# A change to a kernel

A Trainium2 kernel in Tile. Each change is traced through the code before it is run; then its result is given, and at the end why.

## The inputs

From the reference program:

~~~python
kernel_name = 'mk_adj_seq_d2_adj_256_3fcf72'
def setup_inputs(seed: int = 0):
    np.random.seed(seed)
    _w = jnp.asarray
    def _rec_inputs():
        import jax
        import jax.numpy as jnp
        _gk = jax.random.key(seed)
        x = -0.0002928 + 1 * jax.random.normal(jax.random.fold_in(_gk, 1), (16, 1024, 256), jnp.float32)
        _w = (1.0 + jnp.arange(1024, dtype=jnp.float32)) ** -0.5
        _w = _w / _w.mean()
        _pij = jnp.clip(0.0078125 * _w[:, None] * _w[None, :], 0.0, 1.0)
        _a = jax.random.uniform(jax.random.fold_in(_gk, 2), (1024, 1024)) < _pij
        _a = jnp.logical_or(_a, jnp.swapaxes(_a, -1, -2))
        _a = jnp.logical_or(_a, jnp.eye(1024, dtype=bool))
        _af = _a.astype(jnp.float32)
        _af = _af * jax.random.uniform(jax.random.fold_in(_gk, 3), (1024, 1024), jnp.float32, 0.05, 5.41998)
        adj = _af
        return x, adj
    x, adj = _rec_inputs()
    def _L0_gnn_setup():
        import jax, jax.numpy as jnp
        import numpy as np
        B, N, D_IN, D_OUT = (4, 4096, 256, 256)
        key = jax.random.key(seed)
        k1, k2, k3, k4, k5 = jax.random.split(key, 5)
        return {'data': jax.random.normal(k1, (B, N, D_IN), dtype=jnp.float32), 'bias1': jax.random.normal(k2, (N, N), dtype=jnp.float32), 'W1': jax.random.normal(k3, (D_OUT, D_IN), dtype=jnp.float32) * (1.0 / np.sqrt(D_IN)), 'W2': jax.random.normal(k4, (D_OUT,), dtype=jnp.float32) * (1.0 / np.sqrt(D_OUT)), 'b2': jax.random.normal(k5, (1,), dtype=jnp.float32) * 0.01, 'bias2': jnp.zeros((D_OUT,), dtype=jnp.float32)}
    _L0_gnn_all = _L0_gnn_setup()
    _L0_gnn_in = {k: v for k, v in _L0_gnn_all.items() if k in ('W1', 'W2', 'b2', 'bias2', )}
    del _L0_gnn_all
    def _L1_gnn_setup():
        import jax, jax.numpy as jnp
        import numpy as np
        B, C, D = (16, 128, 256)
        key = jax.random.key(seed)
        ks = jax.random.split(key, 12)
        s = 0.05
        return {'h_t': jax.random.normal(ks[0], (B, C, D), jnp.float32), 'A_a': jax.random.normal(ks[1], (C, C), jnp.float32) * s, 'A_m': jax.random.normal(ks[2], (C, C), jnp.float32) * s, 'W1': jax.random.normal(ks[3], (2 * D, D), jnp.float32) * s, 'b1': jax.random.normal(ks[4], (D,), jnp.float32) * s, 'W2': jax.random.normal(ks[5], (D, 1), jnp.float32) * s, 'b2': jax.random.normal(ks[6], (1,), jnp.float32) * s, 'Wa': jax.random.normal(ks[7], (D, D), jnp.float32) * s, 'ba': jax.random.normal(ks[8], (D,), jnp.float32) * s, 'Wm': jax.random.normal(ks[9], (D, D), jnp.float32) * s, 'bm': jax.random.normal(ks[10], (D,), jnp.float32) * s, 'beta1': jnp.float32(1.0), 'beta2': jnp.float32(1.0), 'beta3': jnp.float32(1.0)}
    _L1_gnn_all = _L1_gnn_setup()
    _L1_gnn_in = {k: v for k, v in _L1_gnn_all.items() if k in ('W1', 'b1', 'W2', 'b2', 'Wa', 'ba', 'Wm', 'bm', 'beta1', 'beta2', 'beta3', )}
    del _L1_gnn_all
    return {
        "x": x,
        "adj": adj,
        "L0_gnn_W1": _L0_gnn_in["W1"],
        "L0_gnn_W2": _L0_gnn_in["W2"],
        "L0_gnn_b2": _L0_gnn_in["b2"],
        "L0_gnn_bias2": _L0_gnn_in["bias2"],
        "L1_gnn_W1": _L1_gnn_in["W1"],
        "L1_gnn_b1": _L1_gnn_in["b1"],
        "L1_gnn_W2": _L1_gnn_in["W2"],
        "L1_gnn_b2": _L1_gnn_in["b2"],
        "L1_gnn_Wa": _L1_gnn_in["Wa"],
        "L1_gnn_ba": _L1_gnn_in["ba"],
        "L1_gnn_Wm": _L1_gnn_in["Wm"],
        "L1_gnn_bm": _L1_gnn_in["bm"],
        "L1_gnn_beta1": _L1_gnn_in["beta1"],
        "L1_gnn_beta2": _L1_gnn_in["beta2"],
        "L1_gnn_beta3": _L1_gnn_in["beta3"],
    }
~~~

## The kernel

This version passes the check below. Parts that the changes do not touch are left out, as marked.

~~~python
from contextlib import ExitStack
import concourse.bass as bass
import concourse.tile as tile
from concourse import mybir
from concourse.masks import make_identity
from concourse._compat import with_exitstack
F32 = mybir.dt.float32
AF = mybir.ActivationFunctionType
ALU = mybir.AluOpType
AX = mybir.AxisListType
PSUM = bass.MemoryType.PSUM
P = 128
BANK = 512
GRP = 32
SLOPE = 0.01
NEG = -1.0
BIG = 3.0e38
SPAN = 5000.0
GV = 8
G = 4
W = 8
WIDTHS = (8,) * 13 + (7, 6, 5, 4, 3, 3, 2, 1)
TILES = len(WIDTHS)
SLOTS = [(t, s) for t, width in enumerate(WIDTHS) for s in range(width)]
# ... lines 25 to 30 stand in the diff
def dense_layers(
    ctx: ExitStack,
    tc: tile.TileContext,
    x: bass.AP,
    adj: bass.AP,
    g0_W1: bass.AP,
    g0_W2: bass.AP,
    g0_b2: bass.AP,
    g0_bias2: bass.AP,
    g1_W1: bass.AP,
# ... lines 41 to 51 left out
):
    nc = tc.nc
    B, N, D = x.shape
    C = N // P
    H = D // P
    V = N // BANK
    const = ctx.enter_context(tc.tile_pool(name="const", bufs=1))
    xpool = ctx.enter_context(tc.tile_pool(name="xpool", bufs=1))
    ppool = ctx.enter_context(tc.tile_pool(name="ppool", bufs=4, space=PSUM))
    ident = const.tile([P, P], F32, name="ident")
    make_identity(nc, ident)
    ones = const.tile([P, P], F32, name="ones")
# ... lines 64 to 67 left out
    w1_in = const.tile([P, H, D], F32, name="w1_in")
    nc.sync.dma_start(out=w1_in, in_=g0_W1.rearrange("(h p) i -> p h i", p=P))
    nc.scalar.dma_start(out=x_sb, in_=x_view[0])
    def rows(src, name):
        t = const.tile([P, src.shape[0]], F32, name=name)
        nc.gpsimd.dma_start(out=t, in_=src.partition_broadcast(P))
        return t
    w2_bc = rows(g0_W2, "w2_bc")
    b2_0 = rows(g0_b2, "b2_0")
    bias2_bc = rows(g0_bias2, "bias2_bc")
    adj_sb = const.tile([P, C, N], F32, name="adj_sb")
# ... lines 79 to 81 left out
    wuv = const.tile([P, 2 * H, D], F32, name="wuv")
    nc.sync.dma_start(out=wuv, in_=g1_W1.rearrange("(h p) k -> p h k", p=P))
    wa = const.tile([P, H, D], F32, name="wa")
    nc.sync.dma_start(out=wa, in_=g1_Wa.rearrange("(h p) e -> p h e", p=P))
    wm = const.tile([P, H, D], F32, name="wm")
    nc.sync.dma_start(out=wm, in_=g1_Wm.rearrange("(h p) e -> p h e", p=P))
    b1_col = const.tile([P, H, 1], F32, name="b1_col")
    nc.gpsimd.dma_start(out=b1_col, in_=g1_b1.rearrange("(h p o) -> p h o", p=P, o=1))
    band = const.tile([P, H, 2 * GRP - 1], F32, name="band")
    nc.gpsimd.memset(band, 0.0)
    w2_col = const.tile([P, H, 1], F32, name="w2_col")
    nc.gpsimd.dma_start(out=w2_col, in_=g1_W2.rearrange("(h p) o -> p h o", p=P))
    nc.gpsimd.tensor_copy(band[:, :, GRP - 1 : GRP], w2_col)
    b2_1 = rows(g1_b2, "b2_1")
    be1 = rows(beta1, "be1")
    be2 = rows(beta2, "be2")
    be3 = rows(beta3, "be3")
    bz = rows(g1_ba, "ba_bc")
    bm_bc = rows(g1_bm, "bm_bc")
    nc.vector.tensor_scalar(bm_bc, bm_bc, be3, None, ALU.mult)
    nc.vector.scalar_tensor_tensor(bz, bz, be2, bm_bc, ALU.mult, ALU.add)
    nc.vector.tensor_scalar(wa, wa, be2, None, ALU.mult)
    nc.vector.tensor_scalar(wm, wm, be3, None, ALU.mult)
    w1T = const.tile([P, H, D], F32, name="w1T")
    for i in range(H):
# ... lines 107 to 109 left out
        nc.vector.tensor_copy(w1T[:, i, :], pt[:, :D])
    work = ctx.enter_context(tc.tile_pool(name="work", bufs=1))
    soft = ctx.enter_context(tc.tile_pool(name="soft", bufs=2))
    hid = ctx.enter_context(tc.tile_pool(name="hid", bufs=8))
    spool = ctx.enter_context(tc.tile_pool(name="spool", bufs=2, space=PSUM))
# ... lines 115 to 119 left out
    def transposed(src, name, tag):
        t = work.tile([P, H, N], F32, name=name, tag=tag)
# ... lines 122 to 133 left out
    def batch(b, following):
        xT = transposed(x_sb, "xT", "t0")
        xb = work.tile([P, C, D], F32, name="xb", tag="t1")
        for c in range(C):
            nc.gpsimd.tensor_add(xb[:, c, :], x_sb[:, c, :], bias2_bc)
        if following is not None:
            nc.sync.dma_start(out=x_sb, in_=x_view[following])
        feats = work.tile([P, C, D], F32, name="feats", tag="t2")
        f1 = work.tile([P, C], F32, name="f1")
        for c in range(C):
            pf = ppool.tile([P, BANK], F32, tag="ps", name="pf")
            for h in range(H):
                nc.tensor.matmul(
                    pf[:, :D],
                    lhsT=xT[:, h, c * P : (c + 1) * P],
                    rhs=w1T[:, h, :],
# ... lines 150 to 158 left out
        frow = work.tile([P, N], F32, name="frow")
# ... lines 160 to 169 left out
        hn = work.tile([P, C, D], F32, name="hn")
        for c in range(C):
            e = soft.tile([P, N], F32, name="e")
# ... lines 173 to 198 left out
        hT = transposed(hn, "hT", "t0")
        pu = work.tile([P, H, N], F32, name="pu")
        pw = work.tile([P, H, N], F32, name="pw")
        for k in range(H):
            for g in range(V):
                for which in range(2):
                    pp = ppool.tile([P, BANK], F32, tag="ps", name="pp")
                    for h in range(H):
                        nc.tensor.matmul(
                            pp,
                            lhsT=wuv[:, which * H + h, k * P : (k + 1) * P],
                            rhs=hT[:, h, g * BANK : (g + 1) * BANK],
# ... lines 211 to 218 left out
        mT = work.tile([P, H, N], F32, name="mT")
        for h in range(H):
            for g in range(V):
# ... lines 222 to 231 left out
                nc.vector.tensor_tensor(mT[:, h, cols], pm, hT[:, h, cols], ALU.mult)
        sa = work.tile([P, C, N], F32, name="sa")
        for c in range(C):
            ps = spool.tile([P, V, BANK], F32, name="ps_s")
            for r in range(GRP):
                for k in range(H):
                    hs = []
                    for j in range(P // GRP):
                        u = c * P + j * GRP + r
                        hd = hid.tile([P, N], F32, name="hd")
# ... lines 242 to 247 left out
                        hs.append(hd)
# ... lines 249 to 261 left out
        aT = work.tile([P, H, N], F32, name="aT", tag="t1")
# ... lines 263 to 275 left out
        z = work.tile([P, C, D], F32, name="z", tag="t2")
        for c in range(C):
# ... lines 278 to 280 left out
            for t, w in ((mT, wm), (aT, wa)):
# ... lines 282 to 296 left out
class Timetable:
    def __init__(self):
        self.entries = []
        self.now = 0.0
    def at(self, time, emit):
        self.entries.append((time, len(self.entries), emit))
    def matmuls(self, columns, emit):
        self.at(self.now, emit)
        self.now += columns * 4 / 2400
        return self.now
# ... lines 307 to 310 left out
def edge_layers(
    ctx: ExitStack,
# ... lines 313 to 318 left out
    g0_bias2: bass.AP,
# ... lines 320 to 332 left out
):
    nc = tc.nc
    B, N, D = x.shape
    C = N // P
    H = D // P
    NG = B // G
    I32 = mybir.dt.int32
    const = ctx.enter_context(tc.tile_pool(name="const", bufs=1))
    dram = ctx.enter_context(tc.tile_pool(name="dram", bufs=1, space=bass.MemoryType.DRAM))
    p1 = ctx.enter_context(tc.tile_pool(name="p1", bufs=4, space=PSUM))
    p2 = ctx.enter_context(tc.tile_pool(name="p2", bufs=2, space=PSUM))
    ctx.enter_context(tc.manual_schedule())
    ident = const.tile([P, P], F32, name="ident")
    make_identity(nc, ident)
    adj_sb = const.tile([P, C, N], F32, name="adj_sb")
# ... lines 348 to 353 stand in the diff
    list_stack = ExitStack()
    keep = list_stack.enter_context(tc.tile_pool(name="lists", bufs=1, side="right"))
    keys = list_stack.enter_context(tc.tile_pool(name="keys", bufs=2, side="right"))
    held = {}
    def load_x(b):
        held[b] = xs.tile([P, C, D], F32, name="xh")
        nc.sync.dma_start(out=held[b], in_=x_view[b])
    w1_in = keep.tile([P, H, D], F32, name="w1_in")
    nc.sync.dma_start(out=w1_in, in_=g0_W1.rearrange("(h p) i -> p h i", p=P))
    def rows(src, name, pool=const):
        t = pool.tile([P, src.shape[0]], F32, name=name)
        nc.scalar.dma_start(out=t, in_=src.partition_broadcast(P))
        return t
    b2_0 = rows(g0_b2, "b2_0")
    load_x(0)
    for c in range(C):
        nc.sync.dma_start(out=adj_sb[:, c, :], in_=adj_view[:, c, :])
    w2_col0 = const.tile([P, H, 1], F32, name="w2_col0")
    nc.scalar.dma_start(out=w2_col0, in_=g0_W2.rearrange("(h p o) -> p h o", p=P, o=1))
    w2_k = keep.tile([P, H], F32, name="w2_k")
    nc.scalar.dma_start(out=w2_k, in_=g1_W2.rearrange("(h p) o -> p (h o)", p=P))
    b1_k = keep.tile([P, H], F32, name="b1_k")
    nc.scalar.dma_start(out=b1_k, in_=g1_b1.rearrange("(h p) -> p h", p=P))
    uv_in = keep.tile([P, 2, H, D], F32, name="uv_in")
    for i in range(2):
        nc.scalar.dma_start(
# ... lines 380 to 390 stand in the diff
    be3 = rows(beta3, "be3")
    bz = rows(g1_ba, "ba_bc")
    bm_bc = rows(g1_bm, "bm_bc", keep)
    nc.vector.tensor_scalar(bm_bc, bm_bc, be3, None, ALU.mult)
    nc.vector.scalar_tensor_tensor(bz, bz, be2, bm_bc, ALU.mult, ALU.add)
    nc.vector.tensor_scalar(wa, wa, be2, 0.5, ALU.mult, ALU.mult)
    nc.vector.tensor_scalar(wm, wm, be3, None, ALU.mult)
    b2_h = const.tile([P, 1], F32, name="b2_h")
    nc.vector.tensor_scalar(b2_h, b2_1, 0.5, None, ALU.mult)
    b2_s = const.tile([P, 1], F32, name="b2_s")
    nc.vector.tensor_scalar(b2_s, b2_0, SLOPE, None, ALU.mult)
    w2_rep = keep.tile([P, H, P], F32, name="w2_rep")
# ... lines 403 to 410 stand in the diff
            nc.tensor.transpose(pt[:, o * P : (o + 1) * P], w1_in[:, o, i * P : (i + 1) * P], ident)
        nc.vector.tensor_copy(w1T[:, i, :D], pt[:, :D])
        pw = p1.tile([P, BANK], F32, tag="p1", name="pw")
        for o in range(H):
            nc.tensor.matmul(
                pw[:, :P],
                lhsT=w1_in[:, o, i * P : (i + 1) * P],
                rhs=w2_rep[:, o, :],
                start=(o == 0),
                stop=(o == H - 1),
            )
        nc.vector.tensor_copy(wrow[:, i, :], pw[:, :P])
        nc.vector.tensor_copy(w1T[:, i, D : D + 1], pw[:, :1])
    upper = const.tile([P, P], F32, name="upper")
    nc.gpsimd.memset(upper, 1.0)
    nc.gpsimd.affine_select(
        out=upper,
        in_=upper,
        pattern=[[1, P]],
        compare_op=ALU.is_gt,
        fill=0.0,
        base=0,
        channel_multiplier=-1,
    )
# ... lines 435 to 442 stand in the diff
            number, [[P, H]], base=0, channel_multiplier=1, allow_small_or_imprecise_dtypes=True
        )
        across = keep.tile([P, R], F32, name="across")
        nc.gpsimd.iota(
            across, [[1, R]], base=0, channel_multiplier=0, allow_small_or_imprecise_dtypes=True
        )
        up = keep.tile([P, H], F32, name="up")
        nc.vector.tensor_scalar(up, w2_k, 0.0, None, ALU.is_ge)
        ps = p1.tile([P, BANK], F32, tag="p1", name="ps")
# ... lines 452 to 468 left out
        to_place = keep.tile([P, 2, H, R], F32, name="to_place")
# ... lines 470 to 484 left out
        for i in range(2):
# ... lines 486 to 495 left out
            for h in range(H):
                pw = p1.tile([P, BANK], F32, tag="p1", name="pw")
                for k in range(H):
                    nc.tensor.matmul(
                        pw[:, :R],
# ... lines 501 to 505 left out
                nc.scalar.copy(wuv[:, i, h, :], pw[:, :R])
        pw = p1.tile([P, BANK], F32, tag="p1", name="pw")
        for k in range(H):
            nc.tensor.matmul(
                pw[:, :R],
                lhsT=b1_rep[:, k, :],
                rhs=to_place[:, 0, k, :],
                start=(k == 0),
                stop=(k == H - 1),
            )
        nc.vector.tensor_copy(bu, pw[:, :R])
        nc.vector.memset(bu[:, HALF - 1 : HALF], -BIG)
    table_d = dram.tile([TILES * P, W + 1], F32, name="table_d")
    sa_d = [dram.tile([N * N, G], F32, name=f"sa_d{i}") for i in range(NG)]
# ... lines 520 to 531 stand in the diff
    f_least = const.tile([P, C], F32, name="f_least")
    nc.vector.memset(f_least, BIG)
    def edges():
        lists = 1 + C
        most = max(ROUNDS)
        skip = float(1 << 20)
        rev = keep.tile([P, N], F32, name="rev")
        hub = keep.tile([P, N // SEGS], F32, name="hub")
        rev_h = keep.tile([P, N // SEGS], F32, name="rev_h")
        count = keep.tile([P, lists], F32, name="count")
# ... lines 542 to 546 left out
        at = keep.tile([P, lists, most], I32, name="at")
        recs = [keep.tile([P, r, W + 1], F32, name=f"rec{n}") for n, r in enumerate(ROUNDS)]
        def prepare():
            nc.sync.dma_start(
                out=table_d.rearrange("(p t) f -> p (t f)", p=P), in_=zero[:, : TILES * (W + 1)]
            )
            for q in range(SEGS):
                part = slice(q * HUB, (q + 1) * HUB)
                nc.gpsimd.iota(
                    rev_h[part],
                    [[-P, C], [-1, HUB]],
                    base=N - HUB * q,
# ... lines 559 to 565 left out
            for to, pattern, first in (
                (rev, [[-1, N]], N),
# ... lines 568 to 570 left out
            ):
                nc.gpsimd.iota(
                    to,
                    pattern,
                    base=first,
# ... lines 576 to 581 left out
            for n, rounds in enumerate(ROUNDS):
# ... lines 583 to 592 left out
        def counted(n):
            seen = keys.tile([P, N], F32, name="key", tag="key")
# ... lines 595 to 606 left out
        def placed():
# ... lines 608 to 613 left out
            pieces = keep.tile([P, W, lists], F32, name="pieces")
            full = pieces[:, 0, :]
# ... lines 616 to 618 left out
            nc.vector.tensor_tensor(
                pieces[:, 1:, :],
# ... lines 621 to 625 left out
            flat = pieces.rearrange("p k l -> p (k l)")
# ... lines 627 to 644 left out
            nc.vector.tensor_tensor(short, begin[:, 1:, :], pieces[:, 1:, :], ALU.mult)
# ... lines 646 to 648 left out
            some = keep.tile([P, lists], F32, name="some")
# ... lines 650 to 675 left out
        def keyed(n):
            key = keys.tile([P, N], F32, name="key", tag="key")
            if n == 0:
                key = key[:, : N // SEGS]
# ... lines 680 to 687 left out
        def listed(n, r):
# ... lines 689 to 702 left out
            tc.declare_no_dep(dma.ins, group="table", reason="rows of their own")
            tc.add_to_no_dep_group("table", dma.ins)
        tab = keep.tile([P, TILES, W + 1], F32, name="tab")
        def decode():
# ... lines 707 to 710 left out
            nc.vector.tensor_scalar(v, key, -1.0, float(N), ALU.mult, ALU.add)
            nc.vector.tensor_scalar(v, v, float(N - 1), None, ALU.min)
            nc.vector.tensor_copy(idx_v, v)
            flat = keep.tile([P, TILES, W], F32, name="flat")
            nc.vector.scalar_tensor_tensor(
                flat,
                tab[:, :, W].unsqueeze(2).to_broadcast([P, TILES, W]),
                float(N),
# ... lines 719 to 722 left out
            none = keep.tile([P, TILES, W], F32, name="none")
            nc.vector.tensor_scalar(none, key, 0.0, float(2 * N * N), ALU.is_equal, ALU.mult)
            nc.vector.tensor_tensor(flat, flat, none, ALU.add)
            nc.vector.tensor_copy(idx_s, flat)
        prepare()
        sorted_columns()
        for n in range(lists):
            times.at(36.0 + 1.2 * n, lambda n=n: counted(n))
        times.at(50.0, placed)
        time = 66.0
# ... lines 733 to 742 stand in the diff
        for q in range(C):
            nc.tensor.transpose(
                pt[:, q * P : (q + 1) * P], held[b][:, q, h * P : (h + 1) * P], ident
            )
    def keep_turned(b, h):
        if h == 0:
            st["xT"] = work.tile([P, H, N], F32, name="xT")
            nc.scalar.copy(st["xT"][:, h, :], st.pop(("turn", b, h)))
        else:
            nc.vector.tensor_copy(st["xT"][:, h, :], st.pop(("turn", b, h)))
    def add_bias(b):
        nc.vector.tensor_tensor(
            held[b], held[b], bias2_bc.unsqueeze(1).to_broadcast([P, C, D]), ALU.add
        )
    def rows_of_f(b):
        pr = st["pr"] = p2.tile([P, 2 * BANK], F32, tag="p2", name="pr")
        for k in range(2):
            for h in range(H):
                nc.tensor.matmul(
                    pr[:, k * BANK : (k + 1) * BANK],
                    lhsT=wrow[:, h, :],
# ... lines 764 to 767 left out
    def keep_f(b):
        frow = st["frow"] = work.tile([P, N], F32, name="frow")
        nc.scalar.activation(frow, st.pop("pr"), AF.Identity, bias=b2_0)
        gb = st["gb"] = work.tile([P, 1], F32, name="gb")
        nc.vector.tensor_reduce(gb, frow, AX.X, ALU.max)
        nc.vector.tensor_scalar(gb, gb, -SLOPE, b2_s, ALU.mult, ALU.add)
    def features(b, c2):
        pf = st["pf", c2] = p2.tile([P, 2, BANK], F32, tag="p2", name="pf")
        for i in range(2):
            c = 2 * c2 + i
            for h in range(H):
                nc.tensor.matmul(
                    pf[:, i, : D + 1],
                    lhsT=st["xT"][:, h, c * P : (c + 1) * P],
                    rhs=w1T[:, h, :],
# ... lines 783 to 785 left out
    def keep_features(b, c2):
        if c2 == 0:
            st["feats", b] = two.tile([P, C, D + 1], F32, name="feats")
            st["f99"] = work.tile([P, C], F32, name="f99")
# ... lines 790 to 792 left out
        )
        nc.scalar.activation(
            feats[:, 2 * c2 : 2 * c2 + 2, D], pf[:, :, D], AF.Exp, bias=st["gb"], scale=SLOPE
        )
        for i in range(2):
            c = 2 * c2 + i
            nc.scalar.activation(
                feats[:, c, :D], pf[:, i, :D], AF.Copy, scale=feats[:, c, D : D + 1]
            )
        if c2 == C // 2 - 1:
# ... lines 803 to 809 stand in the diff
    def add_adj(b, c):
        e = st["e", b, c]
        top = st["top", b, c] = two.tile([P, 1], F32, name="top")
        nc.vector.tensor_tensor_reduce(
            e, e, adj_sb[:, c, :], -1.0, BIG, ALU.add, ALU.min, accum_out=top
        )
    def exponentials(b, c):
        e = st["e", b, c]
        nc.scalar.activation(e, e, AF.Exp, bias=st.pop(("top", b, c)), scale=-1.0)
    def turn_e(b, c):
# ... lines 820 to 823 left out
    def keep_eT(b, c):
        eT = st["eT", b, c] = two.tile([P, C, P], F32, name="eT")
# ... lines 826 to 837 left out
    def keep_h(b, c):
        pv = st.pop(("pv", b, c))
        inv = two.tile([P, 1], F32, name="inv")
        nc.vector.reciprocal(inv, pv[:, D : D + 1])
        hn = held[b][:, c, :]
        nc.vector.scalar_tensor_tensor(hn, pv[:, :D], inv, hn, ALU.mult, ALU.add)
    def turn_h(b, i):
        ph = st["ph"] = p1.tile([P, H, 2 * P], F32, tag="p1", name="ph")
        for h in range(H):
            for k in range(2):
                nc.tensor.transpose(
                    ph[:, h, k * P : (k + 1) * P],
                    held[b][:, 2 * i + k, h * P : (h + 1) * P],
                    ident,
                )
    def keep_hT(b, i):
        half, at = divmod(2 * i * P, BANK)
        if at == 0:
            st["hT", b, half] = work.tile([P, H, BANK], F32, name=f"hT{half}")
        st["hTi", b, i] = st["hT", b, half][:, :, at : at + 2 * P]
        nc.scalar.copy(st["hTi", b, i], st.pop("ph"))
    def end(b, i, side, k):
        pp = st["pp", side, k] = p1.tile([P, BANK], F32, tag="p1", name=f"pp{side}")
        for h in range(H):
            nc.tensor.matmul(
                pp[:, :R],
                lhsT=st["hTi", b, i][:, h, k * P : (k + 1) * P],
                rhs=wuv[:, side, h, :],
# ... lines 866 to 868 left out
    def keep_end(b, i, side, k):
        if k == 0:
            st["end", side] = two.tile([P, 2, R], F32, name=f"end{side}")
        e, pp = st["end", side], st.pop(("pp", side, k))
        if side == 0:
            nc.vector.tensor_tensor(e[:, k, :], pp[:, :R], bu, ALU.add)
        else:
            nc.scalar.copy(e[:, k, :], pp[:, :R])
        if k == 1:
            g, j = divmod(b, G)
            rows = slice(2 * i * P, (2 * i + 2) * P)
            nc.sync.dma_start(
                out=(pu_d, pw_d)[side][g][rows, j * R : (j + 1) * R].rearrange(
# ... lines 882 to 885 left out
    def weighed(b, i):
        pp = st["pea"] = p1.tile([P, 2, D], F32, tag="p1", name="pea")
        for k in range(2):
            for h in range(H):
                nc.tensor.matmul(
                    pp[:, k, :],
                    lhsT=st["hTi", b, i][:, h, k * P : (k + 1) * P],
                    rhs=wa[:, h, :],
                    start=(h == 0),
                    stop=(h == H - 1),
                )
    def keep_weighed(b, i):
        g, j = divmod(b, G)
        e = two.tile([P, 2, D], F32, name="ea")
        nc.scalar.copy(e, st.pop("pea"))
        nc.sync.dma_start(
            out=ha_d[g][2 * i * P : (2 * i + 2) * P, j * D : (j + 1) * D].rearrange(
                "(c p) k -> p c k", p=P
# ... lines 904 to 909 stand in the diff
        for c in range(C):
            nc.tensor.matmul(
                pm,
                lhsT=held[b][:, c, h * P : (h + 1) * P],
                rhs=adj_sb[:, c, span],
                start=(c == 0),
                stop=(c == C - 1),
# ... lines 917 to 923 stand in the diff
    def product(b, i):
        pz = st["pz", i] = p1.tile([P, 2, D], F32, tag="p1", name="pz")
        for k in range(2):
            at = (2 * i + k) * P % BANK
            for h in range(H):
                nc.tensor.matmul(
                    pz[:, k, :],
                    lhsT=st["mT"][:, h, at : at + P],
                    rhs=wm[:, h, :],
                    start=(h == 0),
                    stop=(h == H - 1),
# ... lines 935 to 941 stand in the diff
        nc.sync.dma_start(
            out=zb_d[g][2 * i * P : (2 * i + 2) * P, j * D : (j + 1) * D].rearrange(
                "(c p) k -> p c k", p=P
# ... lines 945 to 953 stand in the diff
        if s == 0:
            gu = st["gu", t] = pools["gath"].tile([P, G * R], F32, name="gu", bufs=4)
            nc.gpsimd.indirect_dma_start(
                out=gu,
                out_offset=None,
                in_=pu_d[g],
                in_offset=bass.IndirectOffsetOnAxis(ap=key_u[:, t : t + 1], axis=0),
            )
        gv = st["gv", k] = pools["gath"].tile([P, G * R], F32, name="gv", bufs=GV)
# ... lines 963 to 968 left out
    def scatter(g, lg, i, k):
        t, s = SLOTS[k]
        dma = nc.gpsimd.indirect_dma_start(
# ... lines 972 to 975 left out
            bounds_check=N * N - 1,
# ... lines 977 to 980 left out
    def by_batch(tile):
        return tile.rearrange("p (g r) -> p g r", r=R)
    def compare(k, half):
        if k in [0, *PARTS] and half == 0:
            st["lg"] = pools["gath"].tile([P, PARTS[0], G], F32, name="lg", bufs=3)
        cols, op = ((slice(0, HALF), ALU.max), (slice(HALF, R), ALU.min))[half]
        mv = by_batch(st["gv", k])[:, :, cols]
        mu = by_batch(st["gu", SLOTS[k][0]])[:, :, cols]
        nc.vector.tensor_tensor(mv, mv, mu, op)
    def place_of(k):
        part = next(i for i, end in enumerate(PARTS) if k < end)
        return (PARTS[part - 1] if part else 0), PARTS[part]
    def sums(k, js, lg):
        one = by_batch(st["gv", k])
        i = k - place_of(k)[0]
        if len(js) == G:
# ... lines 997 to 1007 left out
    def scores(g, start, pace, on_vector):
        for k in range(len(SLOTS)):
            time = start + k * pace
            def first(k=k):
                for n in range(AHEAD) if k == 0 else ():
                    fetch(g, n)
                if k + AHEAD < len(SLOTS):
                    fetch(g, k + AHEAD)
                for _ in range(min(len(late), 2 if len(late) > PARTS[0] - 4 else 1)):
                    late.pop(0)()
            def last(k=k):
                k0, k1 = place_of(k)
                lg = st["lg", k0]
                nc.vector.tensor_scalar(
                    lg[:, : k1 - k0, :], lg[:, : k1 - k0, :], 1.0, None, ALU.add
                )
                late.extend(lambda i=i: scatter(g, lg, i, k0 + i) for i in range(k1 - k0))
            times.at(time - (12.0 if k == 0 else 0.0), first)
            times.at(time + 0.1, lambda k=k: compare(k, 0))
            times.at(time + 0.9, lambda k=k: compare(k, 1))
            k0, k1 = place_of(k)
            if k == k0:
                times.at(time + 0.2, lambda k0=k0: st.update({("lg", k0): st["lg"]}))
            summed = lambda js, k=k, k0=k0: sums(k, js, st["lg", k0])
            if on_vector(k):
                times.at(time + 1.7, lambda f=summed: f(range(G)))
            else:
                times.at(time + 2.3, lambda f=summed: f((0, 1)))
                times.at(time + 3.8, lambda f=summed: f((2, 3)))
            if k + 1 == k1:
                times.at(time + 4.6, lambda k=k, k0=k0: gates(k, st["lg", k0]))
                times.at(time + 5.2, last)
# ... lines 1040 to 1052 stand in the diff
            in_=sa_d[g].rearrange("(c p v) g -> p c (v g)", p=P, v=N)[
                :, c0 : c0 + C // 2, vc * P * G : (vc + 1) * P * G
            ],
        )
    def weigh_sa(g, vc, half):
        c0 = half * C // 2
        sat = st["sat", g, vc, half]
        a = adj_sb[:, c0 : c0 + C // 2, vc * P : (vc + 1) * P]
        nc.vector.tensor_tensor(
            sat, sat, a.unsqueeze(3).to_broadcast([P, C // 2, P, G]), ALU.mult
        )
# ... lines 1064 to 1082 stand in the diff
        )
    def add_bz(g, vc):
        zg = st["zg", g, vc]
        nc.vector.tensor_tensor(zg, zg, bz.unsqueeze(1).to_broadcast([P, G, D]), ALU.add)
    def store_z(g, vc):
        zg = st.pop(("zg", g, vc))
        nc.vector.tensor_tensor(zg, zg, st["pzg", g, vc], ALU.add)
        nc.sync.dma_start(
            out=out[g * G : (g + 1) * G, vc * P : (vc + 1) * P, :].rearrange("b p k -> p b k"),
            in_=zg,
        )
    def clear(g, k):
        flat = sa_d[g].rearrange("n g -> (n g)").rearrange("(k p z) -> k p z", p=P, z=1024)
        nc.sync.dma_start(out=flat[k], in_=zero)
    pieces = N * N * G // (P * 1024)
# ... lines 1098 to 1108 left out
    def before(b, c, time):
        times.at(time, lambda: logits(b, c))
        times.at(time + 1.4, lambda: add_adj(b, c))
        times.at(time + 4.5, lambda: exponentials(b, c))
# ... lines 1113 to 1121 left out
    def both_ends(b, i):
        for side in range(2):
            for k in range(2):
                time = times.matmuls(2 * R, lambda side=side, k=k: end(b, i, side, k))
                times.at(time + 0.3, lambda side=side, k=k: keep_end(b, i, side, k))
        time = times.matmuls(4 * D, lambda: weighed(b, i))
        times.at(time + 0.3, lambda: keep_weighed(b, i))
    def messages(b, half, h):
        time = times.matmuls(C * BANK, lambda: message(b, half, h))
        times.at(time + 0.3, lambda: keep_message(b, half, h))
    def products(b, *ids):
        for i in ids:
            time = times.matmuls(4 * D, lambda i=i: product(b, i))
            times.at(time + 0.3, lambda i=i: keep_product(b, i))
        return time + 1.0
    times = Timetable()
    made = edges()
    times.now = 14.0
    begin(0)
    times.at(times.now + 3.0, lambda: add_bias(0))
    times.now += 2.0
# ... lines 1143 to 1191 stand in the diff
        both_ends(b, 1)
        transposes(b, 7)
        if b + 1 < B:
            begin(b + 1)
            times.at(times.now + 3.0, lambda b=b: add_bias(b + 1))
        turned_ends(b, 2)
        attention(b, 6)
        both_ends(b, 2)
        if b + 1 < B:
            begin_f(b + 1)
            begin_features(b + 1, 0)
            before(b + 1, 0, times.now + 1.5)
            begin_features(b + 1, 1)
        attention(b, 7)
# ... lines 1206 to 1211 stand in the diff
    times.now += 1.0
    both_ends(B - 1, 3)
    started.append(times.now + 16.0)
    for half in range(2):
        for h in range(H):
            messages(B - 1, half, h)
        times.now += 1.0
        time = products(B - 1, 2 * half, 2 * half + 1)
# ... lines 1220 to 1226 stand in the diff
        lambda: pools.update(gath=ctx.enter_context(tc.tile_pool(name="gath", bufs=1))),
    )
    for g in range(NG - 1):
        scores(g, started[g], (started[g + 1] - started[g]) / len(SLOTS), lambda k: k % 5 in (1, 3))
    def check():
        ends_f = work.tile([P, 2], F32, name="ends_f")
        nc.vector.tensor_reduce(ends_f[:, 0:1], f_most, AX.X, ALU.max)
        nc.vector.tensor_reduce(ends_f[:, 1:2], f_least, AX.X, ALU.min)
        pe = p1.tile([P, BANK], F32, tag="p1", name="pe")
        for i in range(2):
# ... lines 1237 to 1240 left out
                start=True,
                stop=True,
            )
        wide = work.tile([1, 3], F32, name="wide")
        nc.vector.tensor_reduce(wide[:, 0:1], pe[0:1, :P], AX.X, ALU.max)
        nc.vector.tensor_reduce(wide[:, 1:2], pe[0:1, P : 2 * P], AX.X, ALU.min)
        nc.vector.tensor_tensor(wide[:, 2:3], wide[:, 0:1], wide[:, 1:2], ALU.subtract)
        nc.vector.tensor_scalar(wide[:, 2:3], wide[:, 2:3], SPAN, None, ALU.is_gt)
        far = work.tile([1, 1], I32, name="far")
        nc.vector.tensor_tensor(far, wide[:, 2:3], bad[0:1, :], ALU.max)
# ... lines 1251 to 1285 stand in the diff
    nc = tc.nc
    I32 = mybir.dt.int32
    hold = ctx.enter_context(tc.tile_pool(name="hold", bufs=1))
    flag = hold.tile([1, 1], I32, name="flag")
    edge_layers(tc, *args, flag)
    over = nc.values_load(
        flag[0:1, 0:1],
        min_val=0,
        max_val=1,
        skip_runtime_bounds_check_because="it is a comparison's result",
# ... lines 1296 to 1317 left out
def kernel(**inputs):
# ... lines 1319 to 1325 left out
    for name in _INS:
        a = _np.ascontiguousarray(inputs[name])
        arrays[f"in_{name}_dram"] = a
        args.append(nc.dram_tensor(f"in_{name}_dram", a.shape, _mybir.dt.from_np(a.dtype), kind="ExternalInput").ap())
    shape = arrays["in_x_dram"].shape
    args.append(nc.dram_tensor("out_0_dram", shape, _mybir.dt.float32, kind="ExternalOutput").ap())
# ... lines 1332 to 1335 left out
~~~

## The check

Each version is built for the chip and then run in the instruction-level simulator with its race detector on. The run must end, and the outputs must be finite and agree with the reference within bounds. A version can fail by a data race, a semaphore race, a deadlock, NaN or inf, wrong values, a read of memory that it has not written, or a refusal by the build. The simulator fills memory that was never written with NaN and refuses most reads of bytes that still belong to an earlier tile. Tile gives a tile its slot at its first write; tiles of one tag take their slots in the order in which the code first writes them, while other ready work may be reordered; a deadlock over slots is found when the kernel is built. The race detector takes semaphore waits and drains, with what follows from them, as order. Queue order serves between TensorE's matmuls and transposes, except in the row-tile case below; on another engine it does not order a compute instruction's write after an earlier compute instruction's read, whatever the distance. It also counts as data races, when nothing orders them, two engines on one PSUM bank and 32-partition quadrant, reads included; two matmuls from different row tiles of one tiling mode into one bank and quadrant; and two Pool instructions in which different Q7 cores both read or both write the same 16 partitions, the cores being counted from each operand's start partition. A wait on an engine's compute instruction covers its earlier compute instructions. Most reads of SBUF or PSUM bytes last written under another tensor's name are refused, padding included.

## Change 1, to the kernel above

~~~diff
--- before.py
+++ after.py
@@ -25,6 +25,7 @@
 HUB = 32
 SEGS = P // HUB
 ROUNDS = (11, 10, 6, 5, 4, 4, 4, 4, 4)
+LATER = (0, 1, 2, 3)
 HALF = 136
 R = 2 * HALF
 @with_exitstack
@@ -348,6 +349,7 @@
     adj_view = adj.rearrange("(c p) n -> p c n", p=P)
     x_view = x.rearrange("b (c p) d -> b p c d", p=P)
     first_stack = ExitStack()
+    first = first_stack.enter_context(tc.tile_pool(name="first", bufs=1, side="right"))
     xs = first_stack.enter_context(tc.tile_pool(name="xs", bufs=2, side="right"))
     work = first_stack.enter_context(tc.tile_pool(name="work", bufs=1, side="right"))
     two = first_stack.enter_context(tc.tile_pool(name="two", bufs=2, side="right"))
@@ -380,11 +382,11 @@
             out=uv_in[:, i],
             in_=g1_W1[i * D : (i + 1) * D].rearrange("(h p) k -> p h k", p=P),
         )
-    wa = const.tile([P, H, D], F32, name="wa")
+    wa = first.tile([P, H, D], F32, name="wa")
     nc.scalar.dma_start(out=wa, in_=g1_Wa.rearrange("(h p) e -> p h e", p=P))
     wm = const.tile([P, H, D], F32, name="wm")
     nc.scalar.dma_start(out=wm, in_=g1_Wm.rearrange("(h p) e -> p h e", p=P))
-    bias2_bc = rows(g0_bias2, "bias2_bc")
+    bias2_bc = rows(g0_bias2, "bias2_bc", first)
     b2_1 = rows(g1_b2, "b2_1")
     be1 = rows(beta1, "be1")
     be2 = rows(beta2, "be2")
@@ -403,8 +405,8 @@
     nc.vector.memset(w2_rep, 1.0)
     for o in range(H):
         nc.vector.tensor_scalar(w2_rep[:, o, :], w2_rep[:, o, :], w2_col0[:, o, :], None, ALU.mult)
-    w1T = const.tile([P, H, D + 1], F32, name="w1T")
-    wrow = const.tile([P, H, P], F32, name="wrow")
+    w1T = first.tile([P, H, D + 1], F32, name="w1T")
+    wrow = first.tile([P, H, P], F32, name="wrow")
     for i in range(H):
         pt = p1.tile([P, BANK], F32, tag="p1", name="pt")
         for o in range(H):
@@ -435,8 +437,8 @@
     ones = const.tile([P, P], F32, name="ones")
     nc.gpsimd.memset(ones, 1.0)
     many = const.tile([P, 2], F32, name="many")
-    wuv = const.tile([P, 2, H, R], F32, name="wuv")
-    bu = const.tile([P, R], F32, name="bu")
+    wuv = first.tile([P, 2, H, R], F32, name="wuv")
+    bu = first.tile([P, R], F32, name="bu")
     def sorted_columns():
         number = keep.tile([P, H], F32, name="number")
         nc.gpsimd.iota(
@@ -520,12 +522,14 @@
     pu_d = [dram.tile([N, G * R], F32, name=f"pu_d{g}") for g in range(NG)]
     pw_d = [dram.tile([N, G * R], F32, name=f"pw_d{g}") for g in range(NG)]
     ha_d = [dram.tile([N, G * D], F32, name=f"ha_d{g}") for g in range(NG)]
+    h_d = {b: dram.tile([P, C * D], F32, name=f"h_d{b}") for b in LATER}
+    hT_d = {b: dram.tile([P, H * N], F32, name=f"hT_d{b}") for b in LATER}
     zb_d = [dram.tile([N, G * D], F32, name=f"zb_d{g}") for g in range(NG)]
     key_u = const.tile([P, TILES], I32, name="key_u")
     idx_v = const.tile([P, TILES, W], I32, name="idx_v")
     idx_s = const.tile([P, TILES, W], I32, name="idx_s")
     bad = const.tile([P, 1], I32, name="bad")
-    zero = const.tile([P, 1024], F32, name="zero")
+    zero = first.tile([P, 1024], F32, name="zero")
     nc.gpsimd.memset(zero, 0.0)
     f_most = const.tile([P, C], F32, name="f_most")
     nc.vector.memset(f_most, -BIG)
@@ -733,10 +737,11 @@
         for n in range(lists):
             times.at(time, lambda n=n: keyed(n))
             for r in range(ROUNDS[n]):
-                time += 5.5
+                time += 4.4
                 times.at(time, lambda n=n, r=r: listed(n, r))
         times.at(time + 5.0, decode)
         return time + 6.0
+    pools = {"dense": work}
     st = {}
     def turn(b, h):
         pt = st["turn", b, h] = p2.tile([P, 2 * BANK], F32, tag="p2", name="pt2")
@@ -803,7 +808,7 @@
             nc.vector.tensor_tensor(f_most, f_most, f99, ALU.max)
             nc.vector.tensor_tensor(f_least, f_least, f99, ALU.min)
     def logits(b, c):
-        e = st["e", b, c] = two.tile([P, N], F32, name="e")
+        e = st["e", b, c] = two.tile([P, N], F32, name="e", bufs=3)
         nc.scalar.activation(
             e, st["frow"], AF.Relu, bias=st["f99"][:, c : c + 1], scale=1.0 - SLOPE
         )
@@ -904,6 +909,28 @@
             ),
             in_=e,
         )
+    def put_off(b):
+        nc.sync.dma_start(out=h_d[b], in_=held[b].rearrange("p c d -> p (c d)"))
+        for half in range(2):
+            nc.sync.dma_start(
+                out=hT_d[b].rearrange("p (h n) -> p h n", h=H)[
+                    :, :, half * BANK : (half + 1) * BANK
+                ],
+                in_=st["hT", b, half],
+            )
+    def take_up(b):
+        held[b] = pools["late"].tile([P, C, D], F32, name="h_again", bufs=1)
+        nc.sync.dma_start(out=held[b].rearrange("p c d -> p (c d)"), in_=h_d[b])
+        for half in range(2):
+            st["hT", b, half] = pools["late"].tile(
+                [P, H, BANK], F32, name=f"hT_again{half}", bufs=1
+            )
+            nc.sync.dma_start(
+                out=st["hT", b, half],
+                in_=hT_d[b].rearrange("p (h n) -> p h n", h=H)[
+                    :, :, half * BANK : (half + 1) * BANK
+                ],
+            )
     def message(b, half, h):
         span = slice(half * BANK, (half + 1) * BANK)
         pm = st["pm", h] = p1.tile([P, BANK], F32, tag="p1", name="pm")
@@ -917,7 +944,7 @@
             )
     def keep_message(b, half, h):
         if h == 0:
-            st["mT"] = work.tile([P, H, BANK], F32, name="mT")
+            st["mT"] = pools["dense"].tile([P, H, BANK], F32, name="mT", bufs=1)
         nc.vector.tensor_tensor(
             st["mT"][:, h, :], st.pop(("pm", h)), st["hT", b, half][:, h, :], ALU.mult
         )
@@ -935,7 +962,7 @@
                 )
     def keep_product(b, i):
         g, j = divmod(b, G)
-        zb = two.tile([P, 2, D], F32, name="zb")
+        zb = pools["dense"].tile([P, 2, D], F32, name="zb", bufs=2)
         nc.vector.scalar_tensor_tensor(
             zb, held[b][:, 2 * i : 2 * i + 2, :], be1, st.pop(("pz", i)), ALU.mult, ALU.add
         )
@@ -945,9 +972,9 @@
             ),
             in_=zb,
         )
-    pools = {}
     PARTS = [16, 32, 48, 64, 80, 96, 112, 124, 131, len(SLOTS)]
     AHEAD = 6
+    SA = 4
     late = []
     def fetch(g, k):
         t, s = SLOTS[k]
@@ -1040,13 +1067,16 @@
         ended = start + len(SLOTS) * pace + 4.0
         times.at(ended, lambda: [late.pop(0)() for _ in range(len(late))])
         return ended
-    def load_ha(g):
-        st["ha", g] = pools["late"].tile([P, C, G * D], F32, name="ha_g")
-        nc.sync.dma_start(out=st["ha", g], in_=ha_d[g].rearrange("(c p) k -> p c k", p=P))
+    def load_ha(g, half):
+        c0 = half * C // 2
+        ha = st["ha", g, half] = pools["late"].tile([P, C // 2, G * D], F32, name="ha_g", bufs=3)
+        nc.sync.dma_start(
+            out=ha, in_=ha_d[g].rearrange("(c p) k -> p c k", p=P)[:, c0 : c0 + C // 2, :]
+        )
     def load_sa(g, vc, half):
         c0 = half * C // 2
         sat = st["sat", g, vc, half] = pools["late"].tile(
-            [P, C // 2, P, G], F32, name="sat", bufs=3
+            [P, C // 2, P, G], F32, name="sat", bufs=SA
         )
         nc.sync.dma_start(
             out=sat.rearrange("p c v g -> p c (v g)"),
@@ -1064,19 +1094,18 @@
     def gather(g, vc, half):
         if half == 0:
             st["pzg"] = p2.tile([P, G, D], F32, tag="p2", name="pzg")
-        c0 = half * C // 2
         sat = st.pop(("sat", g, vc, half))
         for j in range(G):
             for c in range(C // 2):
                 nc.tensor.matmul(
                     st["pzg"][:, j, :],
                     lhsT=sat[:, c, :, j],
-                    rhs=st["ha", g][:, c0 + c, j * D : (j + 1) * D],
+                    rhs=st["ha", g, half][:, c, j * D : (j + 1) * D],
                     start=(half == 0 and j % 2 == 0 and c == 0),
                     stop=(half == 1 and j % 2 == 1 and c == C // 2 - 1),
                 )
     def load_zb(g, vc):
-        st["zg", g, vc] = pools["late"].tile([P, G, D], F32, name="zg")
+        st["zg", g, vc] = pools["late"].tile([P, G, D], F32, name="zg", bufs=3)
         nc.sync.dma_start(
             out=st["zg", g, vc].rearrange("p g k -> p (g k)"),
             in_=zb_d[g][vc * P : (vc + 1) * P, :],
@@ -1143,49 +1172,51 @@
     begin_f(0)
     for c2 in range(C // 2):
         begin_features(0, c2)
-    before(0, 0, times.now)
-    before(0, 1, times.now + 3.0)
+    for c in range(3):
+        before(0, c, times.now + 3.0 * c)
     times.now += 8.0
     started = []
     for b in range(B):
+        dense = b > 0 and b - 1 not in LATER
         if b:
             turned_ends(b - 1, 3)
         transposes(b, 0)
         if b:
             both_ends(b - 1, 3)
+            if b - 1 in LATER:
+                times.at(times.now, lambda b=b: put_off(b - 1))
             if b % G == 0:
                 started.append(times.now + 16.0)
-        before(b, 2, times.now)
+        before(b, 3, times.now)
         transposes(b, 1)
-        if b:
+        if dense:
             messages(b - 1, 0, 0)
         attention(b, 0)
-        before(b, 3, times.now)
+        before(b, 4, times.now)
         transposes(b, 2)
-        if b:
+        if dense:
             messages(b - 1, 0, 1)
         attention(b, 1)
-        before(b, 4, times.now)
+        before(b, 5, times.now)
         transposes(b, 3)
-        if b:
+        if dense:
             products(b - 1, 0, 1)
         attention(b, 2)
-        if b:
+        if dense:
             messages(b - 1, 1, 0)
-        before(b, 5, times.now)
+        before(b, 6, times.now)
         transposes(b, 4)
-        if b:
+        if dense:
             messages(b - 1, 1, 1)
         attention(b, 3)
-        before(b, 6, times.now)
+        before(b, 7, times.now)
         transposes(b, 5)
-        time = products(b - 1, 2, 3) if b else times.now
+        time = products(b - 1, 2, 3) if dense else times.now
         if b + 1 < B:
             times.at(time, lambda b=b: load_x(b + 1))
         turned_ends(b, 0)
         attention(b, 4)
         both_ends(b, 0)
-        before(b, 7, times.now)
         transposes(b, 6)
         turned_ends(b, 1)
         attention(b, 5)
@@ -1206,6 +1237,7 @@
         if b + 1 < B:
             before(b + 1, 1, times.now + 0.5)
             begin_features(b + 1, 2)
+            before(b + 1, 2, times.now + 2.5)
             begin_features(b + 1, 3)
     times.now += 1.0
     turned_ends(B - 1, 3)
@@ -1220,7 +1252,7 @@
     for g in range(NG):
         for k in range(pieces):
             n = g * pieces + k
-            times.at(45.0 + 370.0 * n / (NG * pieces), lambda g=g, k=k: clear(g, k))
+            times.at(45.0 + 310.0 * n / (NG * pieces), lambda g=g, k=k: clear(g, k))
     times.at(max(made, started[0] - 30.0), list_stack.close)
     times.at(
         max(made, started[0] - 29.0),
@@ -1251,35 +1283,53 @@
         nc.sync.dma_start(out=flag, in_=far)
     def turn_over():
         first_stack.close()
-        pools["late"] = ctx.enter_context(tc.tile_pool(name="late", bufs=2, side="right"))
+        pools["late"] = pools["dense"] = ctx.enter_context(
+            tc.tile_pool(name="late", bufs=2, side="right")
+        )
     times.at(time + 0.5, check)
     times.at(time + 1.0, turn_over)
-    start = started[-1]
-    ended = scores(NG - 1, start, 4.15, lambda k: k % 8 == 7)
-    halves = [(g, vc, half) for g in range(NG) for vc in range(C) for half in range(2)]
+    order = [*range(1, NG - 1), 0, NG - 1]
+    halves = [(g, vc, half) for g in order for vc in range(C) for half in range(2)]
+    last = halves.index((NG - 1, 0, 0))
+    dense = {}
+    for i, b in enumerate(LATER):
+        at = 8 * i
+        dense[at] = lambda b=b: messages(b, 0, 0)
+        dense[at + 1] = lambda b=b: messages(b, 0, 1)
+        dense[at + 2] = lambda b=b: products(b, 0, 1)
+        dense[at + 3] = lambda b=b: messages(b, 1, 0)
+        dense[at + 4] = lambda b=b: messages(b, 1, 1)
+        dense[at + 5] = lambda b=b: products(b, 2, 3)
     lead = time + 2.0
-    n = (NG - 1) * C * 2
-    pace = (ended - lead - 16.0) / n
-    when = [lead + 14.0 + i * pace for i in range(n)] + [
-        ended + 26.0 + i * 7.0 for i in range(len(halves) - n)
-    ]
-    times.at(lead, lambda: load_ha(0))
+    times.now = lead + 14.0
+    when = []
     for i, (g, vc, half) in enumerate(halves):
-        due = lead + 0.1 * i if i < 2 else when[i - 2] + 0.1
+        when.append(times.now)
+        end_of = times.matmuls(2 * C * D, lambda p=(g, vc, half): gather(*p))
+        if half == 0:
+            times.at(when[i] + 0.05, lambda g=g, vc=vc: st.update({("pzg", g, vc): st["pzg"]}))
+        else:
+            times.at(end_of - 3.0, lambda g=g, vc=vc: add_bz(g, vc))
+            times.at(end_of + 0.5, lambda g=g, vc=vc: store_z(g, vc))
+        if i in dense:
+            dense[i]()
+    ended = scores(
+        NG - 1, started[-1], (when[last] - 30.0 - started[-1]) / len(SLOTS), lambda k: k % 8 == 7
+    )
+    for i, b in enumerate(LATER):
+        times.at(lead + 1.0 if i == 0 else when[8 * i - 2] + 2.0, lambda b=b: take_up(b))
+    for n, (g, half) in enumerate((g, half) for g in order for half in range(2)):
+        due = lead + 0.1 * n if n < 3 else when[(n - 3) // 2 * 16 + 14 + (n - 3) % 2] + 0.1
+        times.at(due, lambda g=g, half=half: load_ha(g, half))
+    for i, (g, vc, half) in enumerate(halves):
+        due = lead + 0.15 + 0.1 * i if i < SA else when[i - SA] + 0.1
         if g + 1 == NG:
             due = max(due, ended + 0.1 + 0.01 * i)
         times.at(due, lambda p=(g, vc, half): load_sa(*p))
-        times.at(when[i] - 3.0, lambda p=(g, vc, half): weigh_sa(*p))
-        times.at(when[i], lambda p=(g, vc, half): gather(*p))
+        times.at(when[i] - 5.0, lambda p=(g, vc, half): weigh_sa(*p))
         if half == 0:
-            due = lead + 0.2 * i if i < 4 else when[i - 3] + 7.4
+            due = lead + 0.2 * i + 0.3 if i < 6 else when[i - 4] + 0.7
             times.at(due, lambda g=g, vc=vc: load_zb(g, vc))
-            times.at(due + 4.0, lambda g=g, vc=vc: add_bz(g, vc))
-            if vc == 1 and g + 1 < NG:
-                times.at(when[i] + 0.2, lambda g=g: load_ha(g + 1))
-            times.at(when[i] + 0.05, lambda g=g, vc=vc: st.update({("pzg", g, vc): st["pzg"]}))
-        else:
-            times.at(when[i] + 7.2, lambda g=g, vc=vc: store_z(g, vc))
     times.run()
 @with_exitstack
 def tile_graph_layers(ctx: ExitStack, tc: tile.TileContext, *args):
~~~

### Trace

1. The diff in order.
- `LATER` is added. A pool `first` (bufs=1, right side) goes below `xs` and takes `wa`, `bias2_bc`, `w1T`, `wrow`, `wuv`, `bu` and `zero` from `const`.
- DRAM tiles `h_d` and `hT_d` are added. `listed` pace goes 5.5 to 4.4. `pools` starts earlier with `"dense": work`. `e` gets 3 slots.
- `put_off` and `take_up` are new. `mT` and `zb` come from `pools["dense"]`.
- `ha_g` is halved with 3 slots, `sat` has 4, `zg` has 3.
- The batch loop moves `before` forward by one and skips the dense work of batches 0-3. `clear` spans 310 µs instead of 370.
- The tail runs groups in order 1, 2, 0, 3, with dense work put between gathers.

2. Lifetime of `first`. Does anything read it after `first_stack.close()`? `wa`, `wuv` and `bu` are read by `weighed`, `end` and `keep_end`, last for batch 15 at `both_ends(B - 1, 3)`. `bias2_bc`, `w1T` and `wrow` end with the start of batch 15. `zero` ends with `clear` at or before 355 µs. The dense work in the tail reads `wm`, `be1` and `adj_sb`, which stay in `const`. Right-side closing order is lists, then `two`, `work`, `xs`, `first`: last in, first out. The name `first` inside `scores` and `prepare` is local to each.

3. Space in the tail, in bytes per partition.
- Printed `const` with `hold`: ident 512, adj_sb 32768, wm 2048, bz 1024, upper and ones 1024, key_u 96, idx_v and idx_s 1344, small columns about 416: 39232.
- `gath`: gu 4 × 4352, gv 8 × 4352, lg 3 × 256: 52992.
- `late`: h_again 8192, hT_again 8192, mT 4096, zb 4096, ha_g 3 × 16384 = 49152, sat 4 × 8192 = 32768, zg 3 × 4096 = 12288: 118784.
- Sum 211008. The Trainium skill's SBUF page gives about 208 KiB usable, 212992. It fits by about 1,800; tiles in left-out lines would have to exceed that. This is tight.

4. Space in the middle: const 39232, first 15712, xs 16384, work about 28832, two about 49856 (with e 12288), gath 52992: 203008, which fits. The lists phase replaces `gath` with printed tiles of well under 50 KiB, and grows by one `e` of 4096.

5. `e` with 3 slots: can a slot be asked for before its old reader? `before(b, 3)` follows `transposes(b, 0)`, so e0 is already turned. `before(b, 7)` follows `transposes(b, 4)`. `before(b+1, 0..2)` take the slots of e5, e6, e7 in rotation, all after `transposes(b, 7)`. `top` keeps 2 slots: for batch 0, `add_adj(2)` is at 7.4 and `exponentials(0)` at 4.5. `f99[:, 2]` for `before(b+1, 2)` comes from `begin_features(b+1, 1)`, earlier. `frow` of b+1 is allocated after `logits(b, 7)`.

6. Is `exponentials` always issued before `turn_e`? A transpose pass is about 1.7 µs, an attention 3.4. In batch 0 `exponentials(0, 2)` is at 10.5, `turn_e(0, 2)` near 14.8. With no dense work, `before(b, 3)` reaches the exponential at +4.5 and its turn at about +10. It holds.

7. `put_off(b - 1)` runs after `both_ends(b - 1, 3)`, so all eight `keep_h` and both `keep_hT` halves are issued. It reads `held[b-1]` and `st["hT", b-1, half]`. `load_x(b + 1)` reuses the xs slot only after `transposes(b, 5)`; new hT tiles come at `turned_ends(b, 0)`. Batches 0-3 are each stored, including 3 at b = 4. All of `h_d` (2048 columns) and `hT_d` (two 512-column halves for each h) is written before `take_up`.

8. `take_up`: h_again has one slot. Batch 1 is taken at `when[6] + 2.0`; batch 0's last `keep_product` is at `when[6] + 0.3`. Batch 3 is at `when[22] + 2.0`, after `dense[21]`. The first is at lead + 1.0, before `dense[0]` near lead + 20.8, and after the late pool opens. `mT` has one slot: `messages(b, 1, 0)` comes after `products(b, 0, 1)`, so half 0 has been used. Shapes agree, [P, H, 512] both ways.

9. `zb_d[0]`: does group 0 load before batch 3 is stored? Group 0 starts at i = 32. `load_zb(0, 0)` is at `when[28] + 0.7`; `dense[26]` wrote rows 0-511 by `when[27] + 0.3`. Rows 512 up come from `dense[29]`; vc = 4 loads at `when[36] + 0.7`. The DRAM dependencies therefore run in the right direction.

10. `ha_g` rotation: n = 0, 1, 2 are (1,0), (1,1), (2,0). n = 3 is at `when[14] + 0.1`, slot of (1,0), last read by gather 14. n = 4 at `when[15] + 0.1`, after (1,1). n = 5 at `when[30]`, n = 6 at `when[31]`, n = 7 at `when[46]`, slot of (0,0), whose last gather is 46. (2,1) is first read at 17. No load overtakes its slot's last gather.

11. `sat`: load i at `when[i-4] + 0.1`, right after gather i-4; weigh at `when[i] - 5`, more than 20 µs later. `zg`: load at `when[i-4] + 0.7`, slot stored at no later than `when[i-4] + 0.5`. For i = 6 the slot is that of m = 0, stored after gather 1.

12. PSUM: pzg is two banks, two slots in p2; pm and pz are in p1. Dense matmuls between the two halves cannot clear pzg's bits, as the Trainium skill's PSUM page limits a clearing to the bank written. `start` stays at j = 0 and 2 of half 0, once for each bank.

13. Group 3 scores: when[48] is about lead + 478, pace about 3.5, `ended` is `when[48] - 26`. Its last `late.extend` is at 134p + 5.2, before 135p + 4. `load_sa` for i = 48 is at `ended + 0.58`, after the last scatters, and about 20 µs before its weighing. With gv 8 and 6 ahead, 2p = 7 exceeds the 3.8 at which sums are issued. Group 0's pace is about 3.11, with the same counts of popped scatters.

14. Lists: 66 + 52 × 4.4 + 6 = 300.8. started[0] falls to about 373, so the close at started[0] - 30 is after `decode`. Clears of `sa_d[0]` end near 122, before its first scatter; each later group is cleared by 355.

15. Weighing: slots, DRAM transfers and order all close. The riskiest new access is the `load_zb` of group 0, closed by `dense[26]` and `dense[29]` against `when[i - 4] + 0.7`; the residual risk is the tail space with under 2 KiB spare, against a build refusal. The forecast is a pass.

Verdict before the run: it passes the check (chance of passing: 82 in 100).

### Result

The version passed the check.

## Why change 1 passed

A near version deadlocked:

~~~text
DeadlockException: Deadlock detected!
Tile zg_14633 (needed by I-14634, InstDMACopy from kernel.py::1109) is waiting for a slot of tag 'zg' (without tag= or offset=, a tile's tag is its name) of pool 'late' (bufs=3); all of that tag's slots are held by zg_14205, zg_14363, zg_14518.
Tile gv_15044 (needed by I-15047, InstDMACopy from kernel.py::990) is waiting for a slot of tag 'gv' (without tag= or offset=, a tile's tag is its name) of pool 'gath' (bufs=8); all of that tag's slots are held by gv_14871, gv_14881, gv_14903, gv_14924, gv_14963, gv_14976, gv_14998, gv_15012.
If the tiles on a line above must be live at the same time, raise bufs= for their tag or give some of them another tag.
[cut]
~~~

From that version to this one:

~~~diff
--- before.py
+++ after.py
@@ -1329,5 +1329,5 @@
         times.at(when[i] - 5.0, lambda p=(g, vc, half): weigh_sa(*p))
         if half == 0:
-            due = lead + 0.2 * i + 0.3 if i < 6 else when[i - 4] + 0.2
+            due = lead + 0.2 * i + 0.3 if i < 6 else when[i - 4] + 0.7
             times.at(due, lambda g=g, vc=vc: load_zb(g, vc))
     times.run()
~~~

Under `tc.manual_schedule()` the timetable fixes issue order, and a `zg` tile gets its slot at the load in `load_zb`. The tag has `bufs=3`, so the load at even i needs the tile whose second gather is i-5 to be finished, and `store_z` is its last reader.

That store is at `end_of + 0.5`. Where no dense work follows gather i-5, `end_of` equals `when[i - 4]`. The passing line loads at `when[i - 4] + 0.7`, 0.2 after the store. The near version loaded at +0.2, 0.3 before it.

Dense work covers odd indices 1, 3 and 5 but not 7, so by the code's arithmetic i = 12 is the first bad case: the load at `when[8] + 0.2` stands ahead of the store at `when[8] + 0.5`, both on `nc.sync`. The load waits for a slot that only the later store frees.

The message names `zg_14633` waiting, with three `zg` tiles holding all slots. These are likely the loads for i = 12 and for i = 6, 8 and 10. The `gv` line is likely a consequence of the same stall.

The rule, from the task's Tile facts and the message: where a queue's order is fixed, a slot that work on that same queue releases must be released by work issued before the write that takes it. The build finds this, so no program reaches a chip.

The trace in hindsight. Step 11 decided it: "slot stored at no later than `when[i-4] + 0.5`" against the load at +0.7 is the margin that the near version reversed. It worked only i = 6, where `dense[1]` gives slack, and not i = 12, where the margin is just 0.2.

Recounted: the tail sum 211008 with about 1,800 spare, 52 rounds to 300.8, 135 slots, and `when[48]` at about lead + 478.

Steps 3, 4, 6, 13 and 14 rest partly on left-out lines (other tiles, `turn_e`, the bodies of `transposes` and `attention`). The pass settles the doubt about tail space for this build.

To carry over. When a hand-timed schedule reuses pool slots, compare the time of each tile's first write with the time of the last reader of the tile `bufs` places earlier, and test the indices where no extra work separates them.
